# A change to a kernel

A Trainium2 kernel in raw Bass. Each change is traced through the code before it is run; then its result is given, and at the end why.

## The inputs

From the reference program:

~~~python
kernel_name = 'mk_flamingo_gated_d1_seqx_r8_4d8fa7'
~~~

The reference program's inputs, by name, type and shape:

~~~text
x: float32 [16, 256, 128]
ctx_1024: float32 [16, 1601, 128]
mask_BxS2_bf1: bool [16, 1601]
g_xattn: float32 [1]
g_ffn: float32 [1]
L0_xattn_Wq: float32 [128, 1024]
L0_xattn_Wk: float32 [128, 256]
L0_xattn_Wv: float32 [128, 256]
L0_xattn_Wo: float32 [1024, 128]
L0_xattn_rel_pos_bias: float32 [16, 384]
L0_ffn_gate_w: float32 [8, 128]
L0_ffn_w1: float32 [8, 128, 512]
L0_ffn_b1: float32 [8, 512]
L0_ffn_w2: float32 [8, 512, 128]
L0_ffn_b2: float32 [8, 128]
~~~

## The kernel

This version passes the check below. Parts that the changes do not touch are left out, as marked.

~~~python
import concourse.bass as bass
from concourse import mybir
from contextlib import ExitStack
B, M, S2, DM = 16, 256, 1601, 128
H, HKV, D = 16, 4, 64
G = H // HKV
QT = M // 128
KT = (S2 + 127) // 128
KP = KT * 128
UNITS = B * HKV
UC = G * M
MAXREL = 384
NEAR = 5
WIN = (NEAR - 1) * 128 + M
SUM_UNIT = 2.0 ** -6
ERING = 4
NE, HID, TOPC = 8, 512, 2
# ... lines 18 to 23 stand in the diff
PA = G * QT * NCH
PA_STEPS = [2, 2, 2, 2, 3, 3, 3, 3, 1, 3, 3, 3, 2]
assert sum(PA_STEPS) == PA and len(PA_STEPS) == KT
PA_FROM = [sum(PA_STEPS[:t]) for t in range(KT + 1)]
KV_ROUNDS = [(r, min(4, KT - r)) for r in range(0, KT, 4)]
KTR = [(0, 7), (7, KT - 7)]
class Unit:
    def __init__(self, reg, c):
        self.reg, self.c = reg, c
        self.g = c % HKV
    def at(self, d):
        return Unit(self.reg, self.c + d)
    def count(self, k, off=0):
        c = k * self.c + off
        return c if self.reg is None else self.reg * (HKV * k) + c
    def batch(self, k=1, off=0):
        c = k * (self.c // HKV) + off
        return c if self.reg is None else self.reg * k + c
    def is_at_most(self, last):
        return self.reg is not None or self.c <= last
    def is_at_least(self, first):
        return self.reg is not None or self.c >= first
def flamingo_block(nc, x, ctxT, mask, g_x, g_f, wq, wkv, wo2, bias_f, bias_far, gateT, w1, b1T, w2, b2,
                   rope_k, rope_q, ident_in, zero_dram, out):
    F32, F16 = mybir.dt.float32, mybir.dt.float16
    ALU = mybir.AluOpType
    ACT = mybir.ActivationFunctionType
    AX = mybir.AxisListType
    ds = bass.ds
    mb_dram = nc.dram_tensor("mask_bias", [B, KP], F16, kind="Internal").ap()
    ctx = ExitStack()
    with ctx:
# ... lines 56 to 61 left out
        X = sb("X", [128, TT, DM])
        WB = sb("WB", [128, H, WIN])
        K1 = sb("K1", [128, HKV, KP], F16)
        K2 = sb("K2", [128, HKV, KP], F16)
        Q1 = sb("Q1", [128, HKV, UC], F16)
        Q2 = sb("Q2", [128, HKV, UC], F16)
        V = sb("V", [128, HKV, KT, D])
        E = sb("E", [128, ERING, UC])
        esum = sb("esum", [128, 2, UC])
        ctx_sb = sb("ctx_sb", [128, KP])
        kr = sb("kr", [128, KT, D])
# ... lines 73 to 87 left out
        xn = sb("xn", [128, TG, DM])
        xnT = sb("xnT", [128, M])
        ident = sb("ident", [128, 128])
# ... lines 91 to 103 left out
        stats = sb("stats", [128, TT, 6])
        mv = sb("mv", [128, TT, 2])
        std = sb("std", [128, TT])
        rstd = sb("rstd", [128, TT])
        nmr = sb("nmr", [128, TT])
        gx = sb("gx", [128, 2])
        tg_ = sb("tg_", [128, 2])
        gate_sb = sb("gate_sb", [128, NE])
        b1_sb = sb("b1_sb", [128, NE * HC])
        iota_r = sb("iota_r", [128, NE])
        r1 = sb("r1", [128, TT])
        r2 = sb("r2", [128, TT])
        r3 = sb("r3", [128, TT])
        onorm = oraw
        Vf = V[:, :, :, :].rearrange("p g t d -> p (g t d)")
        onerow = Vf[0:1, 0:KP // 2].bitcast(F16)
        bigrow = Vf[0:1, KP // 2:KP // 2 + UC // 2].bitcast(F16)
        mask_u8 = Vf[0:B, 1400:1400 + (S2 + 3) // 4].bitcast(mybir.dt.uint8)[:, 0:S2]
        lg, pr, ga, gb, wsel = (Vf[:, i * TT * NE:(i + 1) * TT * NE].rearrange("p (t e) -> p t e", e=NE)
                                for i in range(5))
        b2_sb = Vf[:, 2048:2048 + NE * DM].rearrange("p (e d) -> p e d", e=NE)
# ... lines 125 to 150 stand in the diff
        block = ctx.enter_context(nc.Block())
        N_CONST = 11
        @block.sync
        def _(sp):
            sp.dma_start(X[:, :, :], x.rearrange("b (q p) d -> p (b q) d", p=128)).then_inc(s["x_in"], 16)
            sp.dma_start(mask_u8[:, :], mask).then_inc(s["x_in"], 16)
            for dst, src in ((ident[:, :], ident_in), (wkv_sb[:, :, :], wkv), (wq_sb[:, :], wq),
# ... lines 158 to 161 left out
                sp.dma_start(dst, src).then_inc(s["const_in"], 16)
            sp.wait_ge(s["init_pool"], 1)
            sp.dma_start(ctx_sb[:, 0:S2], ctxT[0, :, :]).then_inc(s["ctx_in"], 16)
            sp.dma_start(WB[:, :, :], bass.AP(tensor=bias_f.tensor, offset=bias_f.offset,
                                              ap=[[1, 128], [bias_f.shape[1], H], [1, WIN]])).then_inc(s["bias_in"], 16)
            sp.wait_ge(s["init_pool"], 5)
            for g in range(HKV):
                sp.dma_start(K1[D:D + 1, g, :], onerow[:, :]).then_inc(s["rows_in"], 16)
                sp.dma_start(Q1[D + 1:D + 2, g, :], bigrow[:, :]).then_inc(s["rows_in"], 16)
# ... lines 171 to 175 left out
            def max_row(A):
                sp.wait_ge(s["mT_sb"], A.count(1, 1))
                sp.dma_start(Q1[D:D + 1, A.g, :].rearrange("o (a b) -> o a b", b=128), mT[:, :])\
                  .then_inc(s["mrow_in"], 16)
            def unit(u):
                if u.g == 1 and u.is_at_most(UNITS - 4):
                    sp.wait_ge(s["kv_ps"], u.count(4, 4 * 3))
                    sp.dma_start(ctx_sb[:, 0:S2], ctxT[ds(u.batch(1, 1), 1), :, :].rearrange("o d k -> (o d) k"))\
                      .then_inc(s["ctx_in"], 16)
                if u.is_at_most(UNITS - 4):
                    mask_row(u.at(3))
                if u.is_at_most(UNITS - 2):
                    max_row(u.at(1))
            sp.wait_ge(s["mb_up"], 3)
            sp.dma_start(mb_dram, mb16[:, :]).then_inc(s["mb_out"], 16)
            sp.wait_ge(s["mb_out"], 16)
            for P in range(3):
                mask_row(Unit(None, P))
            max_row(Unit(None, 0))
            unit(Unit(None, 0))
# ... lines 196 to 208 stand in the diff
                             X[:, ds(t * TG, TG), :]).then_inc(s["out_done"], 16)
            sp.wait_ge(s["out_done"], 16 * (TT // TG))
        def mask_rope(e, bt):
            m = maskT[:, ds(bt, 1), :].rearrange("p o t -> p (o t)").unsqueeze(2).broadcast_to([128, KT, 2 * D])
            return e.tensor_tensor(rkm[:, :, :, :].rearrange("p t a d -> p t (a d)"),
                                   rk[:, :, :, :].rearrange("p t a d -> p t (a d)"), m, ALU.mult)
        @block.gpsimd
        def _(pool):
            pool.memset(ctx_sb[:, S2:KP], 0.0).then_inc(s["init_pool"], 1)
# ... lines 218 to 221 left out
            def add(u, t):
# ... lines 223 to 232 left out
                else:
                    pool.wait_ge(s["sum_up"], u.count(KT - 1, t - 1))
                    pool.tensor_tensor(acc, acc, E[:, n % ERING, :], ALU.add).then_inc(s["sum_up"], 1)
            def k_low(P, r):
                t0, n = KTR[r]
                pool.wait_ge(s["kh_up"], P.count(2, r + 1))
                pool.tensor_tensor(khl[:, t0:t0 + n, D:2 * D], kr[:, t0:t0 + n, :], khl[:, t0:t0 + n, 0:D],
                                   ALU.subtract).then_inc(s["kl_up"], 1)
            def unit(u):
                for t in range(KT):
                    add(u, t)
                    if t in (7, 9) and u.is_at_most(UNITS - 4):
                        k_low(u.at(3), t // 2 - 3)
                    if t == 0 and u.g == 1 and u.is_at_most(UNITS - 4):
                        pool.wait_ge(s["k_rope"], u.count(16, 48))
                        mask_rope(pool, u.batch(1, 1)).then_inc(s["rkm_up"], 1)
            for P in range(3):
                for r in range(2):
                    k_low(Unit(None, P), r)
            unit(Unit(None, 0))
            with pool.Fori(0, B - 1) as b:
                for i in range(1, HKV + 1):
# ... lines 255 to 260 stand in the diff
            act.activation(std[:, :], std[:, :], ACT.Sqrt).then_inc(s["std_up"], 1)
            act.wait_ge(s["const_in"], 16 * N_CONST)
            act.activation(tg_[:, :], gx[:, :], ACT.Tanh).then_inc(s["tanh_up"], 1)
            act.preload_act_table_set("natural_log_exp_and_others")
            def normalise(bt, n):
                if n is not None:
                    act.wait_ge(s["xt_ps"], n)
                for q in range(QT):
                    last = act.activation(xn[:, q, :], X[:, ds(bt * QT + q, 1), :].rearrange("p o d -> p (o d)"),
                                          ACT.Identity, bias=nmr[:, ds(bt * QT + q, 1)],
                                          scale=rstd[:, ds(bt * QT + q, 1)])
                last.then_inc(s["xn_up"], 1)
            def xt_out(n):
                act.wait_ge(s["xt_ps"], n)
                act.activation(xnT[:, :], mp[:, 0:M], ACT.Copy).then_inc(s["xnT_sb"], 1)
            def kv(P, r):
                t0, n = KV_ROUNDS[r]
                act.wait_ge(s["k_rope"], P.count(16, 4 * r + 3))
                if r == 0 and not P.is_at_least(1):
                    act.wait_ge(s["rows_in"], 16 * 2 * HKV)
# ... lines 281 to 335 left out
            def den(u):
                act.wait_ge(s["den_ps"], u.count(1, 1))
                if u.is_at_least(1):
                    act.wait_ge(s["on_up"], u.count(1))
                act.activation(rden[:, :], mp[:, :], ACT.Ln, scale=SUM_UNIT).then_inc(s["rden_up"], 1)
                act.wait_ge(s["rden_up"], u.count(2, 1))
                act.activation(rden[:, :], rden[:, :], ACT.Exp, scale=-1.0).then_inc(s["rden_up"], 1)
            def unit(u):
                P = u.at(3)
                prep = u.is_at_most(UNITS - 4)
                for t in range(KT):
                    if t == KT - 1:
                        o_out(u)
                    next_x = t == 0 and u.g == 1 and prep
                    if next_x:
                        normalise(u.batch(1, 1), u.batch(1, 1))
                    if t + 1 < KT:
                        exp(u, t + 1)
                    elif u.is_at_most(UNITS - 2):
                        exp(u.at(1), 0)
                    if next_x:
                        xt_out(u.batch(1, 2))
                    if t == 1 and u.is_at_least(1):
                        den(u.at(-1))
# ... lines 360 to 365 stand in the diff
            for P in range(3):
                for r in range(8):
                    prep_round(Unit(None, P), r)
            exp(Unit(None, 0), 0)
            unit(Unit(None, 0))
            with act.Fori(0, B - 1) as b:
                for i in range(1, HKV + 1):
                    unit(Unit(b, i))
# ... lines 374 to 398 stand in the diff
            pe.wait_ge(s["ident_up"], 1)
            pe.wait_ge(s["init_dve"], 1)
            pe.wait_ge(s["mask_f_up"], 2)
            for t in range(KT):
                last = pe.transpose(mp[:, t * B:(t + 1) * B], mask_f[:, t * 128:(t + 1) * 128], ident[0:B, 0:B])
            last.then_inc(s["mask_ps"], 1)
            pe.wait_ge(s["mask_sb"], 1)
            pe.wait_ge(s["any_up"], 2)
            pe.matmul(mp[:, 0:B], ones[0:B, :], diag16[:, :], start=True, stop=True).then_inc(s["any_ps"], 1)
            pe.wait_ge(s["any_sb"], 1)
            def xt(b_sem):
                pe.wait_ge(s["xn_up"], b_sem)
                for q in range(QT):
                    last = pe.transpose(mp[:, q * 128:(q + 1) * 128], xn[:, q, :], ident[:, :])
                last.then_inc(s["xt_ps"], 1)
            def kv(P, r):
# ... lines 415 to 420 left out
                for j in range(n):
                    last = pe.matmul(mp_kv[:, j, :], ctx_sb[:, (t0 + j) * 128:(t0 + j + 1) * 128],
                                     wkv_sb[:, P.g, :], start=True, stop=True)
                last.then_inc(s["kv_ps"], 1)
            def q_proj(P):
# ... lines 426 to 428 left out
                for q in range(QT):
                    last = pe.matmul(mp[:, q * 256:(q + 1) * 256], xnT[:, q * 128:(q + 1) * 128],
                                     wq_sb[:, P.g * G * D:(P.g + 1) * G * D], start=True, stop=True)
                last.then_inc(s["q_ps"], 1)
            def k_turn(P, r):
# ... lines 434 to 441 left out
                for j in range(n):
                    last = pe.transpose(mp16[:, j * 128:(j + 1) * 128], khl[:, t0 + j, :], ident16[:, :])
                last.then_inc(s["kt_ps"], 1)
            def q_turn(P):
# ... lines 446 to 449 left out
                for j in range(G):
                    for q in range(QT):
                        c = (j * QT + q) * 128
                        last = pe.transpose(mp16[:, c:c + 128], qhl[:, q, j, :], ident16[:, :])
# ... lines 454 to 475 left out
            def scores(u, t, hf):
# ... lines 477 to 485 left out
                last = pe.matmul(stp[n % 2][:, cols], K2[:, u.g, t * 128:(t + 1) * 128], Q2[:, u.g, cols],
# ... lines 487 to 491 left out
            def pv(u, t):
# ... lines 493 to 496 left out
                for hf in range(2):
                    last = pe.matmul(op[hf * 64:hf * 64 + 64, :], V[:, u.g, t, :],
                                     E[:, n % ERING, hf * 512:hf * 512 + 512], start=(t == 0), stop=(t == KT - 1))
                last.then_inc(s["pv_ps"], 1)
            def den(u):
                pe.wait_ge(s["sum_up"], u.count(KT - 1, KT - 1))
                for hf in range(2):
                    last = pe.matmul(mp[hf * 64:hf * 64 + 64, :], ones[:, 0:64],
                                     esum[:, u.g % 2, hf * 512:hf * 512 + 512], start=True, stop=True)
                last.then_inc(s["den_ps"], 1)
            def out_proj(u):
                pe.wait_ge(s["on_up"], u.count(1, 1))
                for q in range(QT):
                    for hh in range(2):
                        last = pe.matmul(mp[:, q * 128:(q + 1) * 128],
                                         onorm[:, hh * 256 + q * 128:hh * 256 + (q + 1) * 128],
                                         wo_sb[:, u.g * 2 + hh, :], start=(hh == 0), stop=(hh == 1))
                last.then_inc(s["wo_ps"], 1)
# ... lines 515 to 523 left out
            def unit(u):
                P, A = u.at(3), u.at(2)
                prep, passa = u.is_at_most(UNITS - 4), u.is_at_most(UNITS - 3)
                for t in range(KT):
# ... lines 528 to 548 left out
                    if t == 2 and u.is_at_most(UNITS - 2):
                        if u.is_at_least(1):
                            pe.wait_ge(s["rden_up"], u.count(2, -1))
# ... lines 552 to 554 left out
                    if t == 3 and u.is_at_least(1):
                        if u.is_at_most(UNITS - 2):
                            pe.wait_ge(s["mT_sb"], u.count(1, 2))
                        else:
                            pe.wait_ge(s["rden_up"], u.count(2, -1))
                        out_proj(u.at(-1))
                    if prep:
                        if t == 4:
                            if u.is_at_least(1):
                                pe.wait_ge(s["y_up"], u.count(1))
                            else:
                                pe.wait_ge(s["mT_sb"], 2)
# ... lines 567 to 572 stand in the diff
                for r in range(8):
                    if P:
                        for i in range(4 * r, 4 * r + 4):
                            chunk(Unit(None, P - 1), i)
                    if r == 0 and P == 1:
                        turned(1)
# ... lines 579 to 584 left out
            scores(Unit(None, 0), 0, 0)
            scores(Unit(None, 0), 0, 1)
            unit(Unit(None, 0))
            with pe.Fori(0, B - 1) as b:
                for i in range(1, HKV + 1):
                    unit(Unit(b, i))
            for i in range(UNITS - 3, UNITS):
# ... lines 592 to 654 stand in the diff
            dve.wait_ge(s["const_in"], 16 * N_CONST)
            dve.tensor_copy(ident16[:, :], ident[:, :]).then_inc(s["ident_up"], 1)
            dve.wait_ge(s["any_up"], 1)
            dve.tensor_scalar(diag16[:, :], ident[0:B, 0:B], any16[:, 0:1], None, ALU.mult).then_inc(s["any_up"], 1)
            dve.wait_ge(s["mb_up"], 2)
            dve.tensor_scalar(mb16[:, 0:S2], mask_t[:, 0:S2], any16[:, 0:1], None, ALU.mult).then_inc(s["mb_up"], 1)
            dve.wait_ge(s["mask_ps"], 1)
            dve.tensor_copy(maskT[:, :, :].rearrange("p b t -> p t b"),
                            mp[:, 0:KT * B].rearrange("p (t b) -> p t b", t=KT)).then_inc(s["mask_sb"], 1)
            dve.wait_ge(s["any_ps"], 1)
            dve.tensor_copy(anyb[:, :], mp[:, 0:B]).then_inc(s["any_sb"], 1)
            dve.wait_ge(s["std_up"], 1)
            dve.reciprocal(rstd[:, :], std[:, :]).then_inc(s["rstd_up"], 1)
            dve.wait_ge(s["rstd_up"], TT + 1)
# ... lines 669 to 751 left out
            def bias(u, t):
# ... lines 753 to 766 left out
            def den(u):
                dve.wait_ge(s["rden_up"], u.count(2, 2))
                dve.wait_ge(s["o_sb"], u.count(1, 1))
                dve.tensor_tensor(onorm[:, :], oraw[:, :], rden[:, :], ALU.mult).then_inc(s["on_up"], 1)
            def residual(u):
                dve.wait_ge(s["wo_ps"], u.count(1, 1))
                if u.is_at_least(1):
                    dve.wait_ge(s["y_up"], u.count(1))
                xs = X[:, ds(u.batch(QT), QT), :].rearrange("p q d -> p (q d)")
                dve.scalar_tensor_tensor(xs, mp[:, 0:M], tg_[:, 0:1], xs, ALU.mult, ALU.add).then_inc(s["y_up"], 1)
            def unit(u):
                P, A = u.at(3), u.at(2)
                prep, passa = u.is_at_most(UNITS - 4), u.is_at_most(UNITS - 3)
                for t in range(KT):
                    first = min(2, PA_STEPS[t])
                    follows = u.is_at_most(UNITS - 2)
                    for i in range(first):
                        if passa:
                            chunk(A, PA_FROM[t] + i)
                        if t == KT - 1 and i == 0 and follows:
                            bias_first(u.at(1), 0)
                    if t + 1 < NEAR:
                        bias(u, t + 1)
                    if t == KT - 1 and follows:
                        bias_first(u.at(1), 1)
                    if t == 0 and u.is_at_least(1) and follows:
                        minus_max(u.at(1))
                    if t == 2 and u.is_at_least(1):
                        den(u.at(-1))
                    if passa:
                        for i in range(PA_FROM[t] + first, PA_FROM[t + 1]):
                            chunk(A, i)
                    if t == 2 and u.is_at_most(UNITS - 2):
                        m_out(u.at(1))
                    if t == 3 and u.is_at_least(1):
                        residual(u.at(-1))
                    if prep:
                        if 4 <= t < 12:
# ... lines 805 to 810 stand in the diff
                dve.tensor_scalar(WB[:, h, :], WB[:, h, :], far[:, h:h + 1], None, ALU.subtract)\
                   .then_inc(s["bias_up"], 1)
            dve.wait_ge(s["bias_up"], H)
            dve.wait_ge(s["any_sb"], 1)
            dve.wait_ge(s["tanh_up"], 1)
            dve.tensor_scalar(tg_[:, 0:1], tg_[:, 0:1], SUM_UNIT, None, ALU.mult).then_inc(s["tanh_up"], 1)
            dve.wait_ge(s["tanh_up"], 2)
            for P in range(3):
# ... lines 819 to 826 left out
                if P == 1:
                    m_out(Unit(None, 0))
            bias_first(Unit(None, 0), 0)
            bias_first(Unit(None, 0), 1)
            unit(Unit(None, 0))
            with dve.Fori(0, B - 1) as b:
                for i in range(1, HKV + 1):
# ... lines 834 to 919 stand in the diff
    def table(pos, scale):
        f = np.repeat(np.outer(pos.astype(np.float32), inv), 2, axis=-1)
        cos, sin = np.cos(f), np.sin(f)
        sin[:, :D // 2] *= -1
        return (np.stack([cos, sin], 1) * np.float32(scale)).astype(np.float32)
    rk = table(np.arange(KP), 1.0).reshape(KT, 128, 2, D).transpose(1, 0, 2, 3)
    rq = table(M - 1 - np.arange(M), D ** -0.5).reshape(QT, 128, 2, D).transpose(1, 0, 2, 3)
    return np.ascontiguousarray(rk), np.ascontiguousarray(rq), np.eye(128, dtype=np.float32)
def kernel(x, ctx_1024, mask_BxS2_bf1, g_xattn, g_ffn, L0_xattn_Wq, L0_xattn_Wk, L0_xattn_Wv, L0_xattn_Wo,
# ... lines 929 to 935 left out
    wk, wv, wo, bias = a(L0_xattn_Wk), a(L0_xattn_Wv), a(L0_xattn_Wo), a(L0_xattn_rel_pos_bias)
# ... lines 937 to 955 left out
~~~

## The check

Each version is built for the chip and then run in the instruction-level simulator with its race detector on. The run must end, and the outputs must be finite and agree with the reference within bounds. A version can fail by a data race, a semaphore race, a deadlock, NaN or inf, wrong values, a read of memory that it has not written, or a refusal by the build. The simulator fills memory that was never written with NaN and refuses most reads of bytes that still belong to an earlier tile. The race detector takes semaphore waits and drains, with what follows from them, as order. Queue order serves between TensorE's matmuls and transposes, except in the row-tile case below; on another engine it does not order a compute instruction's write after an earlier compute instruction's read, whatever the distance. It also counts as data races, when nothing orders them, two engines on one PSUM bank and 32-partition quadrant, reads included; two matmuls from different row tiles of one tiling mode into one bank and quadrant; and two Pool instructions in which different Q7 cores both read or both write the same 16 partitions, the cores being counted from each operand's start partition. A wait on an engine's compute instruction covers its earlier compute instructions. Most reads of SBUF or PSUM bytes last written under another tensor's name are refused, padding included.

## Change 1, to the kernel above

~~~diff
--- before.py
+++ after.py
@@ -18,6 +18,9 @@
 HC = HID // 128
 TT = B * QT
 TG = 4
+NG = TT // TG
+GC = TG * 128
+SW = 64.0
 BIG_Q, BIG_K = 32768.0, -30528.0
 CHUNKS = [(0, 320, True), (320, 320, True), (640, 481, False), (1121, 480, False)]
 NCH = len(CHUNKS)
@@ -125,26 +128,35 @@
         mask_f = E[0:B, 0:2, :].rearrange("p a c -> p (a c)")[:, 0:KP]
         mask_t = E[0:B, 2:4, :].rearrange("p a c -> p (a c)")[:, 0:KP]
         WBf = WB[:, :, :].rearrange("p h w -> p (h w)")
-        W1 = WBf[:, 0:NE * HID]
-        W2 = WBf[:, NE * HID:2 * NE * HID]
-        XT2 = WBf[:, 2 * NE * HID:2 * NE * HID + TT * 128]
+        NW = NE * HID
+        W1f = WBf[:, 0:NW]
+        W1h, W1l = (WBf[:, NW:2 * NW].bitcast(F16)[:, i * NW:(i + 1) * NW] for i in range(2))
+        W2f = WBf[:, 2 * NW:3 * NW]
+        W2h, W2l = (WBf[:, 0:NW].bitcast(F16)[:, i * NW:(i + 1) * NW] for i in range(2))
+        XTh = K1[:, :, :].rearrange("p g k -> p (g k)")
+        XTl = K2[:, :, :].rearrange("p g k -> p (g k)")
+        xn2 = (xn[:, :, :], kr[:, 0:2 * TG, :].rearrange("p (j a) d -> p j (a d)", j=TG))
         hid = E[:, :, :].rearrange("p r c -> p (r c)")
+        hid_h = Q1[:, :, :].rearrange("p g c -> p (g c)")
+        hid_l = Q2[:, :, :].rearrange("p g c -> p (g c)")
         oe = esum[:, :, :].rearrange("p a c -> p (a c)")
-        xTs = ctx_sb[:, 0:512]
+        xTf = ctx_sb[:, 0:2 * GC]
         stp = [ps(f"st{i}", UC) for i in range(2)]
         pap = [ps(f"pa{i}", 512) for i in range(2)]
         op = ps("op", 512)
         mp = ps("mp", 512)
         mp16 = mp[:, :].bitcast(F16)
+        xt_bank = (mp, pap[1])
         mp_kv = mp[:, :].rearrange("p (t c) -> p t c", t=4)
-        names = """mb_out const_in x_in ctx_in mrow_in rows_in bias_in ffw_in out_done
+        names = """mb_out const_in x_in ctx_in mrow_in rows_in bias_in w1_in w2_in b2_in out_done
             init_pool init_dve ident_up mask_f_up mask_ps mask_sb any_up any_ps any_sb mb_up bias_up
             var_up std_up rstd_up tanh_up rkm_up xn_up xt_ps xnT_sb kv_ps v_sb k_rope kh_up kl_up
             kt_ps k2_sb k1_sb q_ps q_rope qh_up ql_up qt_ps q2_sb q1_sb
             pa_ps pa_seen pa_max pm_red m16_up mt_ps mT_sb st_ps st_half bias_done e_up pv_ps sum_up o_sb den_ps
             rden_up on_up wo_ps y_up
-            f_stats f_std f_rstd f_xn f_xt_ps f_xT_act f_xT_dve f_lg_ps f_lg f_sub f_exp f_gate
-            f_h_ps f_gelu f_o_ps f_ob f_y""".split()
+            ln_stats ln_mv ln_var ln_log ln_rstd w1_hi w1_lo w2_hi w2_lo
+            f_xn f_xt_ps f_xhi f_xf f_xlo f_lg_ps f_lg f_max f_sub f_exp f_iota f_gate
+            f_h_ps f_gelu f_hi f_lo_pool f_lo_dve f_o_ps f_ob f_y""".split()
         s = {n: sem(n) for n in names}
         mbrow_in = [sem(f"mbrow_in{g}") for g in range(HKV)]
         zrow_in = [sem(f"zrow_in{g}") for g in range(HKV)]
@@ -196,13 +208,15 @@
             with sp.Fori(0, B - 1) as b:
                 for i in range(1, HKV + 1):
                     unit(Unit(b, i))
-            for i in range(UNITS - 3, UNITS):
-                unit(Unit(None, i))
+            unit(Unit(None, UNITS - 3))
+            unit(Unit(None, UNITS - 2))
+            sp.wait_ge(s["pa_max"], PA * UNITS)
+            sp.wait_ge(s["bias_done"], (NEAR + 1) * (UNITS - 2))
+            sp.dma_start(W1f.rearrange("p (e h) -> p e h", e=NE), w1.rearrange("e d h -> d e h")).then_inc(s["w1_in"], 16)
             sp.wait_ge(s["bias_done"], (NEAR + 1) * UNITS)
+            sp.dma_start(W2f, w2).then_inc(s["w2_in"], 16)
             sp.wait_ge(s["pv_ps"], KT * UNITS)
-            sp.dma_start(b2_sb[:, :, :], b2.partition_broadcast(128)).then_inc(s["ffw_in"], 16)
-            sp.dma_start(W1.rearrange("p (e h) -> p e h", e=NE), w1.rearrange("e d h -> d e h")).then_inc(s["ffw_in"], 16)
-            sp.dma_start(W2, w2).then_inc(s["ffw_in"], 16)
+            sp.dma_start(b2_sb[:, :, :], b2.partition_broadcast(128)).then_inc(s["b2_in"], 16)
             with sp.Fori(0, TT // TG) as t:
                 sp.wait_ge(s["f_y"], t * (NE * TG) + NE * TG)
                 sp.dma_start(out[ds(t * (TG // QT), TG // QT), :, :].rearrange("b (q p) d -> p (b q) d", p=128),
@@ -255,6 +269,16 @@
                     unit(Unit(b, i))
             for i in range(UNITS - 3, UNITS):
                 unit(Unit(None, i))
+            pool.nop().then_inc(s["f_lo_pool"], 2 * (HC - 1))
+            with pool.Fori(0, NG) as t:
+                for e in range(NE):
+                    for c in range(HC - 1):
+                        if c == 0:
+                            pool.wait_ge(s["f_o_ps"], t * NE + e + 1)
+                        pool.wait_ge(s["f_hi"], t * (NE * HC) + (e + 2) * HC + c + 1)
+                        h = slice(((e % 2) * HC + c) * GC, ((e % 2) * HC + c + 1) * GC)
+                        pool.tensor_tensor(hid_l[:, h], hid[:, h], hid_h[:, h], ALU.subtract)\
+                            .then_inc(s["f_lo_pool"], 1)
         @block.scalar
         def _(act):
             act.wait_ge(s["var_up"], 1)
@@ -360,6 +384,33 @@
                     if prep:
                         if 4 <= t < 12:
                             prep_round(P, t - 4)
+                    if u.reg is None and u.c == UNITS - 2 and t == 9:
+                        rstd_of(0, TT - QT, 1)
+                    if u.reg is None and u.c == UNITS - 1 and 5 <= t < 5 + NG - 1:
+                        tokens_out(t - 5)
+                    if u.reg is None and u.c == UNITS - 1 and 9 <= t:
+                        w2_high(t - 9)
+            def rstd_of(a, b, n):
+                act.wait_ge(s["ln_var"], n)
+                act.activation(std[:, a:b], std[:, a:b], ACT.Ln).then_inc(s["ln_log"], 1)
+                act.wait_ge(s["ln_log"], n)
+                act.activation(rstd[:, a:b], std[:, a:b], ACT.Exp, scale=-0.5).then_inc(s["ln_rstd"], 1)
+            def tokens_out(k):
+                act.wait_ge(s["f_xt_ps"], k + 1)
+                act.activation(XTh[:, k * GC:(k + 1) * GC], xt_bank[k % 2][:, :], ACT.Copy).then_inc(s["f_xhi"], 1)
+                if k >= 2:
+                    act.wait_ge(s["f_lg_ps"], k - 1)
+                act.activation(xTf[:, (k % 2) * GC:(k % 2 + 1) * GC], xt_bank[k % 2][:, :], ACT.Copy)\
+                   .then_inc(s["f_xf"], 1)
+            def gate_exp(a, b, n):
+                act.wait_ge(s["f_sub"], n)
+                act.activation(pr[:, a:b, :], lg[:, a:b, :], ACT.Exp).then_inc(s["f_exp"], 1)
+            def w2_high(q):
+                if q == 0:
+                    act.wait_ge(s["w1_lo"], NE // 2)
+                    act.wait_ge(s["w2_in"], 16)
+                c = slice(q * 2 * HID, (q + 1) * 2 * HID)
+                act.activation(W2h[:, c], W2f[:, c], ACT.Copy, scale=SW).then_inc(s["w2_hi"], 1)
             act.wait_ge(s["rstd_up"], TT + 2)
             normalise(0, None)
             xt_out(1)
@@ -374,25 +425,22 @@
             for i in range(UNITS - 3, UNITS):
                 unit(Unit(None, i))
             den(Unit(None, UNITS - 1))
-            act.wait_ge(s["f_stats"], 2 * TT + 1)
-            act.activation(std[:, :], std[:, :], ACT.Sqrt).then_inc(s["f_std"], 1)
-            act.nop().then_inc(s["f_xT_act"], 1)
-            with act.Fori(0, TT // TG) as t:
-                act.wait_ge(s["f_xt_ps"], t + 2)
-                act.activation(xTs, stp[0][:, 0:512], ACT.Copy).then_inc(s["f_xT_act"], 1)
-            act.wait_ge(s["f_sub"], 2)
-            act.activation(pr[:, :, :], lg[:, :, :], ACT.Exp).then_inc(s["f_exp"], 1)
+            gate_exp(0, TT - TG, 1)
+            rstd_of(TT - QT, TT, 2)
+            tokens_out(NG - 1)
+            gate_exp(TT - TG, TT, 2)
             act.nop().then_inc(s["f_gelu"], HC)
-            with act.Fori(0, TT // TG) as t:
+            with act.Fori(0, NG) as t:
                 for e in range(NE):
+                    act.wait_ge(s["f_hi"], t * (NE * HC) + (e + 1) * HC)
+                    act.wait_ge(s["f_lo_pool"], t * (NE * (HC - 1)) + (e + 1) * (HC - 1))
+                    act.wait_ge(s["f_lo_dve"], t * NE + e + 1)
                     for c in range(HC):
                         k = e * HC + c
                         act.wait_ge(s["f_h_ps"], t * (NE * HC) + k + 1)
-                        if c == 0:
-                            act.wait_ge(s["f_o_ps"], t * NE + e + 1)
-                        act.activation(hid[:, ((e % 2) * HC + c) * 512:((e % 2) * HC + c + 1) * 512],
-                                       stp[k // 2 % 2][:, 512 * (k % 2):512 * (k % 2) + 512], ACT.Gelu,
-                                       bias=b1_sb[:, k:k + 1]).then_inc(s["f_gelu"], 1)
+                        act.activation(hid[:, ((e % 2) * HC + c) * GC:((e % 2) * HC + c + 1) * GC],
+                                       stp[k // 2 % 2][:, GC * (k % 2):GC * (k % 2) + GC], ACT.Gelu,
+                                       bias=b1_sb[:, k:k + 1], scale=1.0 / SW).then_inc(s["f_gelu"], 1)
         @block.tensor
         def _(pe):
             pe.wait_ge(s["const_in"], 16 * N_CONST)
@@ -567,6 +615,24 @@
                         if 4 <= t < 12:
                             prep_round(P, t - 4)
                     pv(u, t)
+                    if u.reg is None and u.c == UNITS - 1:
+                        if 5 <= t < 5 + NG - 1:
+                            tokens_turn(t - 5)
+                        if 6 <= t < 6 + NG - 1:
+                            gate_logits(t - 6)
+            def tokens_turn(k):
+                pe.wait_ge(s["f_xn"], k + 1)
+                if k >= 2:
+                    pe.wait_ge(s["f_xlo"], k - 1)
+                for j in range(TG):
+                    last = pe.transpose(xt_bank[k % 2][:, j * 128:(j + 1) * 128], xn2[k % 2][:, j, :], ident[:, :])
+                last.then_inc(s["f_xt_ps"], 1)
+            def gate_logits(k):
+                pe.wait_ge(s["f_xf"], k + 1)
+                for j in range(TG):
+                    a, c = (k % 2) * GC + j * 128, (k * TG + j) * NE
+                    last = pe.matmul(pap[0][:, c:c + NE], xTf[:, a:a + 128], gate_sb[:, :], start=True, stop=True)
+                last.then_inc(s["f_lg_ps"], 1)
             xt(1)
             pe.wait_ge(s["xnT_sb"], 1)
             for P in range(3):
@@ -592,63 +658,70 @@
                 unit(Unit(None, i))
             last_u = Unit(None, UNITS - 1)
             pe.wait_ge(s["y_up"], UNITS - 1)
+            pe.wait_ge(s["f_xlo"], NG - 1)
             den(last_u)
-            pe.wait_ge(s["rden_up"], 2 * UNITS - 1)
-            out_proj(last_u)
-            pe.nop().then_inc(s["f_xt_ps"], 1)
-            with pe.Fori(0, TT // TG) as t:
-                pe.wait_ge(s["f_xn"], t + 1)
-                pe.wait_ge(s["f_xT_dve"], t + 1)
-                pe.wait_ge(s["f_xT_act"], t + 1)
-                for j in range(TG):
-                    last = pe.transpose(stp[0][:, j * 128:(j + 1) * 128], xn[:, j, :], ident[:, :])
-                last.then_inc(s["f_xt_ps"], 1)
-                pe.wait_ge(s["f_xT_act"], t + 2)
-                pe.wait_ge(s["f_lg"], t + 1)
-                for j in range(TG):
-                    last = pe.matmul(mp[:, j * NE:(j + 1) * NE], xTs[:, j * 128:(j + 1) * 128], gate_sb[:, :],
-                                     start=True, stop=True)
-                last.then_inc(s["f_lg_ps"], 1)
-            pe.wait_ge(s["ffw_in"], 48)
-            pe.wait_ge(s["f_xT_dve"], TT // TG + 1)
             def up(t, e):
+                xc = ds(t * GC, GC)
                 for c in range(HC):
                     k = e * HC + c
+                    wc = slice(k * 128, (k + 1) * 128)
                     pe.wait_ge(s["f_gelu"], t * (NE * HC) + k + 1)
-                    pe.matmul(stp[k // 2 % 2][:, 512 * (k % 2):512 * (k % 2) + 512], W1[:, k * 128:(k + 1) * 128],
-                              XT2[:, ds(t * 512, 512)], start=True, stop=True).then_inc(s["f_h_ps"], 1)
+                    bank = stp[k // 2 % 2][:, GC * (k % 2):GC * (k % 2) + GC]
+                    pe.matmul(bank, W1h[:, wc], XTh[:, xc], start=True, stop=False)
+                    pe.matmul(bank, W1h[:, wc], XTl[:, xc], start=False, stop=False)
+                    pe.matmul(bank, W1l[:, wc], XTh[:, xc], start=False, stop=True).then_inc(s["f_h_ps"], 1)
             def down(t, e):
-                pe.wait_ge(s["f_gelu"], t * (NE * HC) + (e + 2) * HC)
+                pe.wait_ge(s["f_hi"], t * (NE * HC) + (e + 3) * HC)
+                pe.wait_ge(s["f_lo_pool"], t * (NE * (HC - 1)) + (e + 3) * (HC - 1))
+                pe.wait_ge(s["f_lo_dve"], t * NE + e + 3)
                 pe.wait_ge(s["f_ob"], t * NE + e + 1)
                 for j in range(TG):
                     for c in range(HC):
-                        a = ((e % 2) * HC + c) * 512 + j * 128
-                        last = pe.matmul(pap[e % 2][:, j * 128:(j + 1) * 128], hid[:, a:a + 128],
-                                         W2[:, (e * HC + c) * 128:(e * HC + c + 1) * 128],
-                                         start=(c == 0), stop=(c == HC - 1))
+                        a = ((e % 2) * HC + c) * GC + j * 128
+                        wc = slice((e * HC + c) * 128, (e * HC + c + 1) * 128)
+                        o = pap[e % 2][:, j * 128:(j + 1) * 128]
+                        pe.matmul(o, hid_h[:, a:a + 128], W2h[:, wc], start=(c == 0), stop=False)
+                        pe.matmul(o, hid_h[:, a:a + 128], W2l[:, wc], start=False, stop=False)
+                        last = pe.matmul(o, hid_l[:, a:a + 128], W2h[:, wc], start=False, stop=(c == HC - 1))
                 last.then_inc(s["f_o_ps"], 1)
-            pe.nop().then_inc(s["f_o_ps"], 2)
-            with pe.Fori(0, TT // TG) as t:
-                up(t, 0)
+            def group(t, last):
                 for e in range(NE):
                     if e + 1 < NE:
                         up(t, e + 1)
+                    elif not last:
+                        up(t + 1, 0)
                     down(t, e)
+            pe.nop().then_inc(s["f_o_ps"], 2)
+            pe.wait_ge(s["w1_hi"], 1)
+            pe.wait_ge(s["w1_lo"], NE // 2)
+            up(0, 0)
+            pe.wait_ge(s["rden_up"], 2 * UNITS - 1)
+            out_proj(last_u)
+            tokens_turn(NG - 1)
+            gate_logits(NG - 1)
+            pe.wait_ge(s["f_lg"], 2)
+            pe.wait_ge(s["w2_hi"], NE // 2)
+            pe.wait_ge(s["w2_lo"], NE // 2)
+            with pe.Fori(0, NG - 1) as t:
+                group(t, False)
+            group(NG - 1, True)
         @block.vector
         def _(dve):
             dve.memset(ones[:, :], 1.0).then_inc(s["init_dve"], 1)
             dve.memset(mask_f, 0.0).then_inc(s["mask_f_up"], 1)
+            for e in range(NE):
+                dve.memset(iota_r[:, e:e + 1], float(NE - e)).then_inc(s["f_iota"], 1)
             dve.memset(mb16[:, S2:KP], BIG_K).then_inc(s["mb_up"], 1)
             dve.wait_ge(s["x_in"], 32)
             dve.wait_ge(s["mask_f_up"], 1)
             dve.tensor_copy(mask_f[:, 0:S2], mask_u8[:, :]).then_inc(s["mask_f_up"], 1)
             for j in range(TT):
-                dve.bn_stats(stats[:, j, :], X[:, j, :]).then_inc(s["f_stats"], 1)
+                dve.bn_stats(stats[:, j, :], X[:, j, :]).then_inc(s["ln_stats"], 1)
             dve.wait_ge(s["mask_f_up"], 2)
             dve.tensor_reduce(any16[:, :], mask_f, AX.X, ALU.max).then_inc(s["any_up"], 1)
             dve.tensor_scalar(mask_t, mask_f, -1.0, -BIG_K, ALU.add, ALU.mult).then_inc(s["mb_up"], 1)
             for j in range(TT):
-                dve.wait_ge(s["f_stats"], j + 1)
+                dve.wait_ge(s["ln_stats"], j + 1)
                 dve.bn_aggr(mv[:, j, :], stats[:, j, :]).then_inc(s["rstd_up"], 1)
             dve.wait_ge(s["rstd_up"], TT)
             dve.tensor_scalar(std[:, :], mv[:, :, 1], 1e-5, None, ALU.add).then_inc(s["var_up"], 1)
@@ -805,6 +878,60 @@
                             prep_round(P, t - 4)
                     if t == 12 and passa:
                         maxima(A)
+                    if u.reg is None and u.c == UNITS - 2:
+                        if t == 5:
+                            token_stats(0, TT - QT)
+                        if t == 8:
+                            token_var(0, TT - QT)
+                    if u.reg is None and u.c == UNITS - 1:
+                        if t == 0:
+                            w1_high()
+                        if t in (1, 4):
+                            w1_low(t // 2)
+                            w1_low(t // 2 + 1)
+                        if 4 <= t < 4 + NG - 1:
+                            token_norm(t - 4)
+                        if 5 <= t < 5 + NG - 1:
+                            token_low(t - 5)
+                        if t >= 10:
+                            w2_low(t - 10)
+            def token_stats(a, b):
+                for j in range(a, b):
+                    dve.bn_stats(stats[:, j, :], X[:, j, :]).then_inc(s["ln_stats"], 1)
+            def token_var(a, b):
+                for j in range(a, b):
+                    dve.wait_ge(s["ln_stats"], TT + j + 1)
+                    dve.bn_aggr(mv[:, j, :], stats[:, j, :]).then_inc(s["ln_mv"], 1)
+                dve.wait_ge(s["ln_mv"], b)
+                dve.tensor_scalar(std[:, a:b], mv[:, a:b, 1], 1e-5, None, ALU.add).then_inc(s["ln_var"], 1)
+            def w1_high():
+                dve.wait_ge(s["w1_in"], 16)
+                dve.wait_ge(s["bias_done"], (NEAR + 1) * (UNITS - 1))
+                dve.tensor_scalar(W1h, W1f, SW, None, ALU.mult).then_inc(s["w1_hi"], 1)
+            def w1_low(q):
+                c = slice(q * 2 * HID, (q + 1) * 2 * HID)
+                dve.wait_ge(s["w1_hi"], 1)
+                dve.scalar_tensor_tensor(W1l[:, c], W1f[:, c], SW, W1h[:, c], ALU.mult, ALU.subtract)\
+                   .then_inc(s["w1_lo"], 1)
+            def w2_low(q):
+                c = slice(q * 2 * HID, (q + 1) * 2 * HID)
+                dve.wait_ge(s["w2_hi"], q + 1)
+                dve.scalar_tensor_tensor(W2l[:, c], W2f[:, c], SW, W2h[:, c], ALU.mult, ALU.subtract)\
+                   .then_inc(s["w2_lo"], 1)
+            def token_norm(k):
+                dve.wait_ge(s["ln_rstd"], 1 if k < NG - 1 else 2)
+                if k >= 2:
+                    dve.wait_ge(s["f_xt_ps"], k - 1)
+                for j in range(TG):
+                    i = k * TG + j
+                    last = dve.tensor_scalar(xn2[k % 2][:, j, :], X[:, i, :], mv[:, i, 0:1], rstd[:, i:i + 1],
+                                             ALU.subtract, ALU.mult)
+                last.then_inc(s["f_xn"], 1)
+            def token_low(k):
+                dve.wait_ge(s["f_xhi"], k + 1)
+                dve.wait_ge(s["f_xf"], k + 1)
+                c = slice(k * GC, (k + 1) * GC)
+                dve.tensor_tensor(XTl[:, c], xt_bank[k % 2][:, :], XTh[:, c], ALU.subtract).then_inc(s["f_xlo"], 1)
             mask_rope(nc.vector, 0).then_inc(s["rkm_up"], 1)
             dve.wait_ge(s["bias_in"], 16)
             for h in range(H):
@@ -834,86 +961,98 @@
                     unit(Unit(b, i))
             for i in range(UNITS - 3, UNITS):
                 unit(Unit(None, i))
-            last_u = Unit(None, UNITS - 1)
-            den(last_u)
-            residual(last_u)
-            dve.wait_ge(s["y_up"], UNITS)
-            for j in range(TT):
-                dve.bn_stats(stats[:, j, :], X[:, j, :]).then_inc(s["f_stats"], 1)
-            for j in range(TT):
-                dve.wait_ge(s["f_stats"], TT + j + 1)
-                dve.bn_aggr(mv[:, j, :], stats[:, j, :]).then_inc(s["f_rstd"], 1)
-            dve.wait_ge(s["f_rstd"], TT)
-            dve.tensor_scalar(std[:, :], mv[:, :, 1], 1e-5, None, ALU.add).then_inc(s["f_stats"], 1)
-            dve.wait_ge(s["f_std"], 1)
-            dve.reciprocal(rstd[:, :], std[:, :]).then_inc(s["f_rstd"], 1)
-            dve.memset(iota_r[:, :], 0.0).then_inc(s["f_rstd"], 1)
-            dve.wait_ge(s["f_rstd"], TT + 2)
-            for e in range(NE):
-                dve.memset(iota_r[:, e:e + 1], float(NE - e)).then_inc(s["f_rstd"], 1)
-            dve.nop().then_inc(s["f_xT_dve"], 1)
-            dve.nop().then_inc(s["f_lg"], 1)
-            with dve.Fori(0, TT // TG) as t:
-                dve.wait_ge(s["f_xt_ps"], t + 1)
-                for j in range(TG):
-                    last = dve.tensor_scalar(xn[:, j, :], X[:, ds(t * TG + j, 1), :].rearrange("p o d -> p (o d)"),
-                                             mv[:, ds(t * TG + j, 1), 0:1].rearrange("p o d -> p (o d)"),
-                                             rstd[:, ds(t * TG + j, 1)], ALU.subtract, ALU.mult)
-                last.then_inc(s["f_xn"], 1)
-                dve.wait_ge(s["f_xt_ps"], t + 2)
-                dve.wait_ge(s["f_xT_act"], t + 2)
-                dve.tensor_copy(XT2[:, ds(t * 512, 512)], stp[0][:, 0:512]).then_inc(s["f_xT_dve"], 1)
-                dve.wait_ge(s["f_lg_ps"], t + 1)
-                dve.tensor_copy(lg[:, ds(t * TG, TG), :], mp[:, 0:TG * NE].rearrange("p (j e) -> p j e", e=NE))\
-                   .then_inc(s["f_lg"], 1)
-            def wide(v):
-                return v[:, :].unsqueeze(2).broadcast_to([128, TT, NE])
             g_count = [0]
             def gate(ins):
                 g_count[0] += 1
                 ins.then_inc(s["f_gate"], 1)
                 dve.wait_ge(s["f_gate"], g_count[0])
-            dve.wait_ge(s["f_lg"], TT // TG + 1)
-            dve.tensor_reduce(r1[:, :], lg[:, :, :], AX.X, ALU.max).then_inc(s["f_sub"], 1)
-            dve.wait_ge(s["f_sub"], 1)
-            dve.tensor_tensor(lg[:, :, :], lg[:, :, :], wide(r1), ALU.subtract).then_inc(s["f_sub"], 1)
-            dve.wait_ge(s["f_exp"], 1)
-            gate(dve.tensor_reduce(r1[:, :], pr[:, :, :], AX.X, ALU.add))
-            gate(dve.reciprocal(r2[:, :], r1[:, :]))
-            gate(dve.tensor_tensor(pr[:, :, :], pr[:, :, :], wide(r2), ALU.mult))
-            order = iota_r[:, :].unsqueeze(1).broadcast_to([128, TT, NE])
-            def first_max(src, sel, best):
-                gate(dve.tensor_reduce(best[:, :], src, AX.X, ALU.max))
-                gate(dve.tensor_tensor(sel, src, wide(best), ALU.is_equal))
-                gate(dve.tensor_tensor(sel, sel, order, ALU.mult))
-                gate(dve.tensor_reduce(r3[:, :], sel, AX.X, ALU.max))
-                gate(dve.tensor_tensor(sel, order, wide(r3), ALU.is_equal))
-            first_max(pr[:, :, :], wsel[:, :, :], r1)
-            gate(dve.tensor_scalar(ga[:, :, :], wsel[:, :, :], -2.0, None, ALU.mult))
-            gate(dve.tensor_tensor(ga[:, :, :], ga[:, :, :], pr[:, :, :], ALU.add))
-            first_max(ga[:, :, :], gb[:, :, :], r2)
-            gate(dve.tensor_tensor(wsel[:, :, :], wsel[:, :, :], gb[:, :, :], ALU.add))
-            gate(dve.tensor_tensor(wsel[:, :, :], wsel[:, :, :], pr[:, :, :], ALU.mult))
-            gate(dve.scalar_tensor_tensor(r3[:, :], r1[:, :], 1e-9, r2[:, :], ALU.add, ALU.add))
-            gate(dve.reciprocal(r1[:, :], r3[:, :]))
-            gate(dve.tensor_tensor(wsel[:, :, :], wsel[:, :, :], wide(r1), ALU.mult))
-            gate(dve.tensor_scalar(wsel[:, :, :], wsel[:, :, :], tg_[:, 1:2], None, ALU.mult))
-            dve.nop().then_inc(s["f_ob"], 1)
-            dve.wait_ge(s["ffw_in"], 48)
-            with dve.Fori(0, TT // TG) as t:
+            def gate_start(a, b, n):
+                def wide(v):
+                    return v[:, a:b].unsqueeze(2).broadcast_to([128, b - a, NE])
+                dve.wait_ge(s["f_lg_ps"], b // TG)
+                dve.tensor_copy(lg[:, a:b, :], pap[0][:, a * NE:b * NE].rearrange("p (t e) -> p t e", e=NE))\
+                   .then_inc(s["f_lg"], 1)
+                dve.wait_ge(s["f_lg"], n)
+                dve.tensor_reduce(r1[:, a:b], lg[:, a:b, :], AX.X, ALU.max).then_inc(s["f_max"], 1)
+                dve.wait_ge(s["f_max"], n)
+                dve.tensor_tensor(lg[:, a:b, :], lg[:, a:b, :], wide(r1), ALU.subtract).then_inc(s["f_sub"], 1)
+            def gate_weights(a, b, n):
+                def wide(v):
+                    return v[:, a:b].unsqueeze(2).broadcast_to([128, b - a, NE])
+                order = iota_r[:, :].unsqueeze(1).broadcast_to([128, b - a, NE])
+                p_, w_, a_, b_ = (v[:, a:b, :] for v in (pr, wsel, ga, gb))
+                q1, q2, q3 = (v[:, a:b] for v in (r1, r2, r3))
+                def first_max(src, sel, best, best_wide):
+                    gate(dve.tensor_reduce(best, src, AX.X, ALU.max))
+                    gate(dve.tensor_tensor(sel, src, best_wide, ALU.is_equal))
+                    gate(dve.tensor_tensor(sel, sel, order, ALU.mult))
+                    gate(dve.tensor_reduce(q3, sel, AX.X, ALU.max))
+                    gate(dve.tensor_tensor(sel, order, wide(r3), ALU.is_equal))
+                dve.wait_ge(s["f_exp"], n)
+                gate(dve.tensor_reduce(q1, p_, AX.X, ALU.add))
+                gate(dve.reciprocal(q2, q1))
+                gate(dve.tensor_tensor(p_, p_, wide(r2), ALU.mult))
+                first_max(p_, w_, q1, wide(r1))
+                gate(dve.tensor_scalar(a_, w_, -2.0, None, ALU.mult))
+                gate(dve.tensor_tensor(a_, a_, p_, ALU.add))
+                first_max(a_, b_, q2, wide(r2))
+                gate(dve.tensor_tensor(w_, w_, b_, ALU.add))
+                gate(dve.tensor_tensor(w_, w_, p_, ALU.mult))
+                gate(dve.scalar_tensor_tensor(q3, q1, 1e-9, q2, ALU.add, ALU.add))
+                gate(dve.reciprocal(q1, q3))
+                gate(dve.tensor_tensor(w_, w_, wide(r1), ALU.mult))
+                gate(dve.tensor_scalar(w_, w_, tg_[:, 1:2], None, ALU.mult))
+            def hidden_parts(t, e):
+                for c in range(HC):
+                    h = slice(((e % 2) * HC + c) * GC, ((e % 2) * HC + c + 1) * GC)
+                    if c == 0:
+                        dve.wait_ge(s["f_o_ps"], t * NE + e + 1)
+                    dve.wait_ge(s["f_gelu"], t * (NE * HC) + (e + 1) * HC + c + 1)
+                    dve.tensor_copy(hid_h[:, h], hid[:, h]).then_inc(s["f_hi"], 1)
+                dve.wait_ge(s["f_hi"], t * (NE * HC) + (e + 3) * HC)
+                dve.tensor_tensor(hid_l[:, h], hid[:, h], hid_h[:, h], ALU.subtract).then_inc(s["f_lo_dve"], 1)
+            def expert_out(t, e):
+                dve.wait_ge(s["f_o_ps"], t * NE + e + 3)
+                o = oe[:, (e % 2) * GC:(e % 2 + 1) * GC].rearrange("p (j d) -> p j d", j=TG)
+                b2e = b2_sb[:, e:e + 1, :].broadcast_to([128, TG, DM])
+                dve.scalar_tensor_tensor(o, pap[e % 2][:, :].rearrange("p (j d) -> p j d", j=TG), 1.0 / SW, b2e,
+                                         ALU.mult, ALU.add).then_inc(s["f_ob"], 1)
+                dve.wait_ge(s["f_ob"], t * NE + e + 3)
+                for j in range(TG):
+                    xs = X[:, ds(t * TG + j, 1), :].rearrange("p o d -> p (o d)")
+                    w = wsel[:, ds(t * TG + j, 1), e:e + 1].rearrange("p o d -> p (o d)")
+                    if e:
+                        dve.wait_ge(s["f_y"], t * (NE * TG) + (e - 1) * TG + j + 1)
+                    dve.scalar_tensor_tensor(xs, o[:, j, :], w, xs, ALU.mult, ALU.add).then_inc(s["f_y"], 1)
+            def group(t, last):
                 for e in range(NE):
-                    dve.wait_ge(s["f_o_ps"], t * NE + e + 3)
-                    o = oe[:, (e % 2) * 512:(e % 2) * 512 + 512].rearrange("p (j d) -> p j d", j=TG)
-                    b2e = b2_sb[:, e:e + 1, :].broadcast_to([128, TG, DM])
-                    dve.tensor_tensor(o, pap[e % 2][:, :].rearrange("p (j d) -> p j d", j=TG), b2e, ALU.add)\
-                       .then_inc(s["f_ob"], 1)
-                    dve.wait_ge(s["f_ob"], t * NE + e + 2)
-                    for j in range(TG):
-                        xs = X[:, ds(t * TG + j, 1), :].rearrange("p o d -> p (o d)")
-                        w = wsel[:, ds(t * TG + j, 1), e:e + 1].rearrange("p o d -> p (o d)")
-                        if e:
-                            dve.wait_ge(s["f_y"], t * (NE * TG) + (e - 1) * TG + j + 1)
-                        dve.scalar_tensor_tensor(xs, o[:, j, :], w, xs, ALU.mult, ALU.add).then_inc(s["f_y"], 1)
+                    if e + 1 < NE:
+                        hidden_parts(t, e + 1)
+                    elif not last:
+                        hidden_parts(t + 1, 0)
+                    expert_out(t, e)
+            dve.wait_ge(s["pv_ps"], KT * (UNITS - 2))
+            gate_start(0, TT - TG, 1)
+            w2_low(NE // 2 - 1)
+            last_u = Unit(None, UNITS - 1)
+            den(last_u)
+            gate_weights(0, TT - TG, 1)
+            residual(last_u)
+            dve.wait_ge(s["y_up"], UNITS)
+            token_stats(TT - QT, TT)
+            token_var(TT - QT, TT)
+            token_norm(NG - 1)
+            token_low(NG - 1)
+            gate_start(TT - TG, TT, 2)
+            dve.nop().then_inc(s["f_hi"], 2 * HC)
+            dve.nop().then_inc(s["f_lo_dve"], 2)
+            dve.nop().then_inc(s["f_ob"], 2)
+            dve.wait_ge(s["b2_in"], 16)
+            hidden_parts(0, 0)
+            with dve.Fori(0, NG - 1) as t:
+                group(t, False)
+            gate_weights(TT - TG, TT, 2)
+            group(NG - 1, True)
 def _constants():
     import numpy as np
     inv = np.float32(1) / (np.float64(10000.0) ** (np.arange(0, D, 2, dtype=np.float32) / np.float32(D)).astype(np.float64)).astype(np.float32)
~~~

### Trace

1. Hunks, in order.
   - Constants: NG = TT//TG = 8, GC = 512, SW = 64.
   - Views: W1f, W1h/W1l, W2f, W2h/W2l over WB; XTh/XTl over K1/K2; the second xn2 over kr; hid_h/hid_l over Q1/Q2; xTf over ctx_sb; xt_bank = (mp, pap[1]). Semaphores are renamed and added.
   - SP: the w1, w2 and b2 loads are split over w1_in, w2_in and b2_in, and unit 63 is dropped.
   - Pool: hid_l parts for c = 0..2, with f_lo_pool primed by 6.
   - ACT: hooks in units 62 and 63, then a new tail.
   - PE: token transposes and gate logits inside unit 63, then a new tail that places `up(0, 0)` before out_proj.
   - DVE: hooks in units 62 and 63, then a new tail.

2. WB regions. WB is 16*768 = 12288 words per partition, which is 3*4096. W1f takes 0..4095 (heads 0 to 5), W1h/W1l take 4096..8191 (heads 5 to 10), and W2f takes 8192..12287. Can the w1 load overwrite a bias still needed? SP waits for bias_done >= 6*62, so units 0..61 are done, and for pa_max >= 32*64. Units 62 and 63 use heads 8..15, above W1f. `w1_high` waits for bias_done >= 6*63, which covers heads 8..11. W2f waits for 6*64. W2h and W2l reuse W1f; `act.wait_ge(s["w1_lo"], NE // 2)` comes first, and w2_low follows w2_hi. The chunk body that increments pa_max is left out. The orders that are printed hold.

3. K1/K2 as token storage. Flat width is 4*1664 = 6656, and the tokens need 8*512 = 4096. Unit 63 (g = 3) reads 4992 upward, so tokens_out(0..6), writing 0..3583, does not touch it. Group 2 (3328..4991) belongs to unit 62, whose scores ACT consumed before reaching unit 63, t = 11. No overlap with live keys.

4. Token pipeline in unit 63.
   - Trip k = 0: DVE normalises at t = 4, PE transposes at t = 5 into mp, ACT copies, and DVE takes the low part at t = 5. Is mp still read by residual(62)? That is DVE work at t = 3, before `last.then_inc(s["f_xn"], 1)`, for which PE waits.
   - Trip k = 2: the PE waits for f_xlo >= 1, so bank mp is free; DVE waits for f_xt_ps >= 1 before rewriting xn; ACT waits for f_lg_ps >= 1 before rewriting xTf.
   - Trip k = 6 at t = 11: f_xlo >= 5 and f_lg_ps >= 5, both supplied by earlier iterations.
   - token_low waits for f_xhi and f_xf, so ACT and DVE do not read one bank together. Logits go to pap[0], another bank. No cycle appears here.

5. LayerNorm statistics. Rows 0..29 are taken in unit 62 at t = 5. Are their residuals finished? Batch 14 ends with unit 59, and residual(61), at t = 3 of unit 62, has waited for y_up >= 61. ln_stats waits reach 32+30, and ln_mv >= 30. ln_var is 1 here, and becomes 2 only from `token_var(TT - QT, TT)` in the tail. Rows 0..29 are in order.

6. Gate storage in V. lg, pr, ga, gb and wsel fill 0..1279, inside groups 0 and 1 (0..1663). `dve.wait_ge(s["pv_ps"], KT * (UNITS - 2))` covers unit 61, the last reader of group 1. b2 at 2048..3071 waits for all pv. Clear.

7. Steady-state counts in the experts, with n = 8t+e. f_hi starts at 8 and reaches 4(n+3) after expert n; Pool waits for (e+2)*4+c+1, its exact copy. f_lo_pool starts at 6 and reaches 3(n+3), as down expects. Gelu for n waits for f_hi >= 4(n+1), f_lo_pool >= 3(n+1) and f_lo_dve >= n+1, that is, the readers of n-2. hidden_parts waits for f_o_ps >= n+1, that is, down(n-2). These counts agree.

8. Tail startup: who provides the first f_gelu? `up` does `pe.wait_ge(s["f_gelu"], t * (NE * HC) + k + 1)`; for `up(0, 0)` this asks for 1, 2, 3, 4. The printed increments are `act.nop().then_inc(s["f_gelu"], HC)` and the Gelu activations after it, all on ACT.

9. What precedes that nop on ACT? `den(Unit(None, UNITS - 1))`, `gate_exp(0, TT - TG, 1)`, `rstd_of(TT - QT, TT, 2)`, `tokens_out(NG - 1)`, `gate_exp(TT - TG, TT, 2)`, then the nop. rstd_of begins with `act.wait_ge(s["ln_var"], n)` with n = 2. ACT's den completes, since den_ps comes before `up(0, 0)` on PE. gate_exp completes too, since f_sub = 1 comes from gate_start. ACT then stands at ln_var >= 2 with f_gelu = 0.

10. Who raises ln_var to 2? On DVE the tail is gate_start, w2_low(3), den, gate_weights, `residual(last_u)`, the y_up wait, token_stats, token_var. residual first executes `dve.wait_ge(s["wo_ps"], u.count(1, 1))`, which is wo_ps >= 64. So ln_var remains 1 until the last out_proj.

11. Who raises wo_ps to 64? Only `out_proj(last_u)`. PE's tail reads `den(last_u)`, the f_o_ps nop, the w1_hi and w1_lo waits, `up(0, 0)`, the rden_up wait, `out_proj(last_u)`. PE therefore stops in `up(0, 0)` at f_gelu >= 1 before it can issue out_proj.

12. Could anything break the ring? It is: PE needs f_gelu from ACT; ACT needs ln_var = 2 from DVE; DVE needs wo_ps = 64 from PE. Each wait stands ahead of the needed increment in its own engine's program. Could PE's reorder window help? The Trainium skill, on TensorE, says only weight loads are pulled ahead; matmuls start in program order, and out_proj's increment sits on a matmul. In the removed code out_proj came before every `up`, and the last LayerNorm needed no f_gelu. The ring stands on every schedule.

13. Remaining places. gate_logits(7) rewrites pap[0] after f_xn >= 8, which follows gate_start's read. The F16 pairs are SBUF operands, and token_low has one PSUM input, so both are legal. Pool touches no PSUM. The nop increments prime distinct semaphores.

14. Weighing. Unit 63 and the regions it reuses show no race or unwritten read before the tail. The cycle in steps 8 to 12 is met on every schedule, before any expert matmul. The forecast is that PE, ACT and DVE stop for ever at `up(0, 0)`, `rstd_of(TT - QT, TT, 2)` and `residual(last_u)`.

Verdict before the run: it deadlocks (chance of passing: 3 in 100).

### Result

The version deadlocked.

~~~text
DeadlockException: Deadlock detected!
simulate(): machine quiescent with 35 timeline(s) still parked — deadlock:
  core 0 I-2018: parked on SemWait { wait: SyncWait { sync_type: semaphore, id: 166, ant_name: Some("ln_var"), wait_mode: sem_ge_imm, wait_value: Some(2), wait_reg: None }, receive_overhead_ns: 8 }
  core 0 I-4826: parked on SemWait { wait: SyncWait { sync_type: semaphore, id: 186, ant_name: Some("f_gelu"), wait_mode: sem_ge_imm, wait_value: Some(1), wait_reg: None }, receive_overhead_ns: 29 }
[cut]
~~~

## Trying a fix

Steps 8 to 12 found this ring: I-2018 is ACT's `ln_var` wait for 2, I-4826 PE's `f_gelu` wait for 1. The `wo_ps` waiter is cut. The repair can prime `f_gelu` before `rstd_of`; moving the nop keeps `up(0, 0)` early.

~~~diff
--- before.py
+++ after.py
@@ -426,9 +426,9 @@
                 unit(Unit(None, i))
             den(Unit(None, UNITS - 1))
+            act.nop().then_inc(s["f_gelu"], HC)
             gate_exp(0, TT - TG, 1)
             rstd_of(TT - QT, TT, 2)
             tokens_out(NG - 1)
             gate_exp(TT - TG, TT, 2)
-            act.nop().then_inc(s["f_gelu"], HC)
             with act.Fori(0, NG) as t:
                 for e in range(NE):
~~~

ACT's den needs only `den_ps` and earlier `on_up`, so `f_gelu` reaches 4 and all four waits of `up(0, 0)` pass; out_proj then feeds residual and `ln_var`. The risk is the `stp` banks being released early, but every exp read precedes ACT's den, whose own waits follow them. Totals of `f_gelu` are unchanged. A fault hidden in the tail, or in left-out lines, remains possible, but the recounted tail waits agree. Chance of passing: 86 in 100.

The patched version passed the check.

The run confirms that the ring is gone and that the simulator meets no later fault; the patched version was not run on a chip. The patch cures the fault and keeps `up(0, 0)` ahead of `out_proj(last_u)`; it gives up nothing of the change. The forecast's "needs only `den_ps` and earlier `on_up`" is false: den also waits for `rden_up`, raised by its own Ln. Placing `up(0, 0)` directly after `out_proj(last_u)`, with the nop left late, would not mend it: ahead of the nop ACT also waits in `tokens_out(NG - 1)` for PE's `tokens_turn(NG - 1)`, and in the second `gate_exp` for `f_sub`, which needs `gate_logits(NG - 1)`. `up(0, 0)` would have to follow `gate_logits(NG - 1)`, at the cost of its early placement.

## Why change 1 failed

The rule comes from the code: no wait may stand, in its own engine's program, ahead of an increment on which its own release depends through other engines. Before the change, `out_proj`, the token transposes and the gate logits all stood ahead of every `up`, so the priming nop could come late. The Trainium skill says a nop's increment is no completion signal, but PE already passed `den(last_u)`'s wait on `sum_up`, which the sums over unit 63's exponentials feed, so the score banks have been read. A chip would hang as well, since the skill names unsatisfiable semaphore waits as a hang cause; not run.

The trace in hindsight. The forecast was right, and by the true cause; steps 8 to 12 decide the case and hold. Recounted: `f_hi` 4(n+3), `f_lo_pool` 3(n+3), weight regions of 4096 words, gate storage to 1279, all correct. The pass of the patched version supports the closures of steps 2 to 7 and 13 as far as the simulator goes. Step 2 left the chunk body open because its lines are left out.

To carry over. When work for the next phase is hoisted ahead of a previous phase's last instruction, find the instruction that primes its semaphore and check that nothing before it on that engine depends, directly or through other engines, on any instruction now queued behind the hoisted work.
